# A change to a kernel

A Trainium2 kernel in raw Bass. Each change is traced through the code before it is run; then its result is given, and at the end why.

## The inputs

The reference program's inputs, by name, type and shape:

~~~text
x: float32 [3125, 256]
src: int32 [50000]
dst: int32 [50000]
edge_attr_18: float32 [50000, 18]
edge_type_16: int32 [50000]
L0_gnn_Wqkv: float32 [256, 512]
L0_gnn_bqkv: float32 [512]
L0_gnn_Wk_rpe: float32 [18, 128]
L0_gnn_bk_rpe: float32 [128]
L0_gnn_Wq_rpe: float32 [18, 128]
L0_gnn_bq_rpe: float32 [128]
L1_gnn_relvectors: float32 [16, 256]
L1_gnn_w_ih: float32 [768, 256]
L1_gnn_w_hh: float32 [768, 256]
L1_gnn_b_ih: float32 [768]
L1_gnn_b_hh: float32 [768]
~~~

## The kernel

This version passes the check below. Parts that the changes do not touch are left out, as marked.

~~~python
from contextlib import ExitStack, contextmanager
import concourse.bass as bass
import numpy as np
from concourse import mybir
ALU = mybir.AluOpType
ACT = mybir.ActivationFunctionType
AX_X = mybir.AxisListType.X
F32 = mybir.dt.float32
BF16 = mybir.dt.bfloat16
I32 = mybir.dt.int32
P = 128
N, E = 3125, 50000
DIM, H, D, RP, NREL = 256, 16, 8, 18, 16
DH = H * D
NT = -(-N // P)
NPAD = NT * P
LAST = N - (NT - 1) * P
EP, EC = 125, 400
G = 8
TWO = 2 * G
J = -(-((E + NT * (P - 1)) // P) // TWO) * TWO
EPAD = E + P
SCALE = D ** -0.5
BIG = 1e30
SKIP = float(1 << 17)
REC = 24
C_ONE, C_SRC, C_DST, C_TYPE, C_RANK = 18, 19, 20, 21, 22
# ... lines 28 to 33 left out
def chunks(engine, count, body):
    with engine.Fori(0, count // body) as n:
        yield engine.snap(n * body)
def makers(nc, ctx, stage):
    sems = []
    def give_back():
        nc.clear_and_free_semaphores(sems)
        nc.all_engine_barrier()
    def sem(name):
        sems.append(nc.alloc_semaphore(f"{stage}_{name}"))
        return sems[-1]
    ctx.callback(give_back)
    return (lambda name, shape, dt: ctx.enter_context(nc.sbuf_tensor(f"{stage}_{name}", shape, dt)),
            lambda name, shape, dt: ctx.enter_context(nc.psum_tensor(f"{stage}_{name}", shape, dt)), sem)
class Shared:
    pass
def constants(nc, s, sb):
    s.iota = sb("iota", [P, P], F32)
    s.iota_b = sb("iota_b", [P, P], BF16)
    s.pcol = sb("pcol", [P, 1], F32)
    s.before = sb("before", [P, P], F32)
    s.after = sb("after", [P, P], F32)
# ... lines 56 to 66 stand in the diff
        hiTi = [sb(f"hiTi{k}", [100, E // 100], I32) for k in range(2)]
        hiTf = [sb(f"hiTf{k}", [100, E // 100], F32) for k in range(2)]
# ... lines 69 to 76 stand in the diff
            def _(sp):
                for k, name in enumerate(("src", "dst", "type")):
# ... lines 79 to 85 stand in the diff
                sp.wait_ge(hi_out, 2)
                for k in range(2):
                    sp.dma_start(s.hiT[k].rearrange("(a b) -> a b", a=100), hiTf[k][:, :]).then_inc(pads, 16)
                sp.wait_ge(pads, 64)
            @block.gpsimd
            def _(pool):
                pool.iota(iota_i[:, :], pattern=[[1, P]], base=0, channel_multiplier=0).then_inc(iotas, 1)
                pool.iota(pcol_i[:, :], pattern=[[0, 1]], base=0, channel_multiplier=1).then_inc(iotas, 1)
                for t in (s.ident, s.before, s.after):
                    pool.memset(t[:, :], 0.0 if t is s.ident else 1.0).then_inc(filled, 1)
# ... lines 96 to 98 left out
                pool.affine_select(out=s.before[:, :], in_=s.before[:, :], compare_op=ALU.is_gt, fill=0.0,
                                   base=0, pattern=[[-1, P]], channel_multiplier=1).then_inc(filled, 1)
# ... lines 101 to 109 stand in the diff
                dve.memset(pad[:, DIM + DH + C_DST:DIM + DH + C_DST + 1], -1.0).then_inc(base_done, 1)
                dve.memset(s.ones[:, :], 1.0).then_inc(dve_done, 1)
                dve.memset(s.rec[:, :, C_ONE:C_ONE + 1], 1.0).then_inc(dve_done, 1)
                dve.memset(s.rec[:, :, REC - 1:REC], 0.0).then_inc(dve_done, 1)
                dve.memset(s.eps[:, 0:1], EPS_NORM).then_inc(dve_done, 1)
                dve.wait_ge(iotas, 2)
                dve.tensor_copy(s.iota[:, :], iota_i[:, :]).then_inc(dve_done, 1)
                dve.tensor_copy(s.iota_b[:, :], iota_i[:, :]).then_inc(dve_done, 1)
                dve.tensor_copy(s.pcol[:, :], pcol_i[:, :]).then_inc(dve_done, 1)
                dve.wait_ge(filled, 4)
                dve.tensor_copy(s.ident_b[:, :], s.ident[:, :]).then_inc(dve_done, 1)
# ... lines 121 to 126 left out
                dve.wait_ge(loads, 48)
                for k in range(2):
                    dve.tensor_scalar(tmp[2 * k][:, :], ints[k][:, :], 7, None, ALU.arith_shift_right).then_inc(dve_done, 1)
                    dve.tensor_scalar(tmp[2 * k + 1][:, :], ints[k][:, :], 127, None, ALU.bitwise_and).then_inc(dve_done, 1)
# ... lines 131 to 144 stand in the diff
        wide = sb("wide", [NT, 3, P], F32)
        gone = sb("gone", [NT, J], F32)
        iotaj_i = sb("iotaj_i", [P, J], I32)
        iotaj = sb("iotaj", [P, J], F32)
        fl = sb("fl", [P, 2, J], F32)
# ... lines 150 to 156 stand in the diff
            def _(pool):
# ... lines 158 to 166 stand in the diff
            def _(dve):
                n = [0]
                def link(ins):
# ... lines 170 to 176 stand in the diff
                link(dve.tensor_scalar(small_i[:, 1:2], small_i[:, 0:1], 7, None, ALU.arith_shift_right))
                link(dve.tensor_copy(nch, small_i[:, 1:2]))
                link(dve.tensor_tensor_scan(incl[:, :], s.ones[0:NT, :], count[:, :], 0.0, ALU.mult, ALU.add))
# ... lines 180 to 186 stand in the diff
                link(dve.tensor_scalar(gone[:, :], iotaj[0:NT, :], cend, None, ALU.is_ge))
                link(dve.tensor_scalar(small[:, 6:7], nch, -float(P), n_t, ALU.mult, ALU.add))
                link(dve.memset(wide[:, 0, :], 1.0))
                link(dve.tensor_scalar(wide[:, 1, :], s.ones[0:NT, :], small[:, 6:7], None, ALU.mult))
                dve.wait_ge(sums, 3)
                link(dve.tensor_scalar(s.base[k][:, :], pt, float(P), None, ALU.mult))
                link(dve.tensor_scalar(fl[:, 0, :], pt, float(NT - 1), None, ALU.min))
                link(dve.tensor_copy(s.tile_of[k][:, :], fl[0:1, 0, :]))
                link(dve.tensor_scalar(fl[:, 1, :], iotaj[:, :], float(P), None, ALU.mult))
# ... lines 196 to 324 stand in the diff
        out = [sb(f"rec_out{q}", [EP, REC], F32) for q in range(G)]
        at = sb("rec_at", [EP, G], I32)
        copied, idx_copied = sem("copied"), sem("idx_copied")
        scattered = [sem(f"rec_scattered{q}") for q in range(G)]
        with nc.Block() as block:
            @block.vector
            def _(dve):
                with chunks(dve, EC, G) as i:
                    for q in range(G):
                        dve.wait_ge(scattered[q], i * 2 + 16)
                        dve.tensor_copy(out[q][:, :], s.rec[:, bass.ds(i + q, 1), :]).then_inc(copied, 1)
                        dve.tensor_copy(at[:, q:q + 1], s.place[:, bass.ds(i + q, 1)]).then_inc(idx_copied, 1)
            @block.gpsimd
            def _(pool):
                for q in range(G):
                    pool.dma_start(out[q][:, :], s.recs[E:E + EP, :]).then_inc(scattered[q], 16)
                with chunks(pool, EC, G) as i:
                    for q in range(G):
                        pool.wait_ge(copied, i + q + 1)
                        pool.wait_ge(idx_copied, i + q + 1)
                        pool.sem_inc(s.pool_passed, 1)
                        pool.indirect_dma_start(
                            out=s.recs, out_offset=bass.IndirectOffsetOnAxis(ap=at[:, q:q + 1], axis=0),
# ... lines 348 to 413 stand in the diff
        psT = [pb(f"psT{a}", [P, 2 * 512], BF16) for a in range(2)]
        psV = [pb(f"psV{a}", [P, 512], F32) for a in range(4)]
        rec = sb("rec_in", [P, 2, G, REC], F32)
# ... lines 417 to 429 left out
        with nc.Block() as block:
            @block.sync
            def _(sp):
                first = [sp.alloc_register(f"rows_first{q}") for q in range(G)]
                with chunks(sp, J, TWO) as i:
                    for half in range(2):
                        g = i + half * G
                        sp.load(first, s.start_of[1][0:1, bass.ds(g, G)])
                        sp.wait_ge(rec_free, g + G)
                        for q in range(G):
                            at = sp.snap(first[q], min_val=0, max_val=E)
                            sp.dma_start(rec[:, half, q, :], s.recs[bass.ds(at, P), :]).then_inc(rec_in[half], 16)
# ... lines 442 to 528 left out
def stage_scores(nc, s, io):
    with ExitStack() as ctx:
        sb, pb, sem = makers(nc, ctx, "scores")
# ... lines 532 to 543 left out
        w_in, kept, rel_made, low_made = sem("w_in"), sem("kept"), sem("rel_made"), sem("low_made")
# ... lines 545 to 547 left out
        with nc.Block() as block:
# ... lines 549 to 599 left out
            def _(pe):
# ... lines 601 to 604 left out
                with chunks(pe, J, TWO) as i:
                    for half in range(2):
# ... lines 607 to 617 left out
                        for q in range(G):
# ... lines 619 to 622 left out
                            pe.matmul(psQ[q % 4][:, 0:2 * DH], aT[:, q, :], Wr[:, :], start=True, stop=False,
                                      skip_group_check=True)
# ... lines 625 to 647 left out
def stage_softmax(nc, s):
    L = NG * P
    with ExitStack() as ctx:
        sb, pb, sem = makers(nc, ctx, "softmax")
        ps = [pb(f"sm_ps{a}", [P, 512], F32) for a in range(6)]
# ... lines 653 to 655 left out
        key = sb("keyrow", [P, L + 1], F32)
# ... lines 657 to 670 left out
        step, handed, pe_step, masked, key_rows = sem("step"), sem("handed"), sem("pe_step"), sem("masked"), sem("key_rows")
# ... lines 672 to 680 left out
                def link(ins):
                    n[0] += 1
                    ins.then_inc(step, 1)
                    dve.wait_ge(step, n[0])
# ... lines 685 to 761 left out
            def _(act):
                for g in range(NG):
                    act.wait_ge(sc_turned, g + 1)
                    act.activation(sc[:, g * P:(g + 1) * P], ps[2 + g % 2][:, 0:P], ACT.Copy).then_inc(sc_evicted, 1)
                act.wait_ge(handed, 8)
                for g in range(NG):
                    act.activation(sc[:, g * P:(g + 1) * P], sc[:, g * P:(g + 1) * P], ACT.Exp).then_inc(exps, 1)
                for g in range(NG):
                    act.wait_ge(ex_turned, g + 1)
                    act.activation(s.score[:, :, :].rearrange("p (b g) h -> p b g h", g=NG)[:, :, g, :],
                                   ps[g % 2][:, 0:P].rearrange("p (b h) -> p b h", h=H), ACT.Copy).then_inc(ex_evicted, 1)
# ... lines 773 to 805 left out
        sb, pb, sem = makers(nc, ctx, "attend")
        ps = [pb(f"att_ps{a}", [P, 512], F32) for a in range(4)]
# ... lines 808 to 811 left out
        weighted, copied, oh_made, summed, added, zeroed = (sem("weighted"), sem("copied"), sem("oh_made"),
                                                            sem("summed"), sem("added"), sem("zeroed"))
        with nc.Block() as block:
            @block.sync
            def _(sp):
                first = [sp.alloc_register(f"att_first{q}") for q in range(G)]
                with chunks(sp, J, TWO) as i:
                    for half in range(2):
                        g = i + half * G
                        sp.load(first, s.start_of[0][0:1, bass.ds(g, G)])
                        sp.wait_ge(weighted, g + G)
                        for q in range(G):
                            at = sp.snap(first[q], min_val=0, max_val=E)
                            sp.dma_start(val[:, half, q, :], s.rows[bass.ds(at, P), 0:DIM]).then_inc(val_in[half], 16)
# ... lines 826 to 839 left out
            def _(act):
                with chunks(act, J, TWO) as i:
                    for half in range(2):
                        g = i + half * G
                        act.wait_ge(summed, g + G)
                        act.activation(msg[:, half, :, DIM:UW], s.score[:, bass.ds(g, G), :], ACT.Copy).then_inc(copied, G)
# ... lines 846 to 882 left out
        sb, pb, sem = makers(nc, ctx, "norm")
# ... lines 884 to 890 left out
        x_in, step, normed, rooted, stored = sem("x_in"), sem("step"), sem("normed"), sem("rooted"), sem("stored")
        full = NT - 1
        with nc.Block() as block:
            @block.sync
            def _(sp):
                sp.wait_ge(step, 1)
                sp.dma_start(x[:, 0:full, :], io["x"][0:full * P, :].rearrange("(t p) f -> p t f", p=P)).then_inc(x_in, 16)
                sp.dma_start(x[0:LAST, full, :], io["x"][full * P:N, :]).then_inc(x_in, 16)
                sp.wait_ge(normed, NT)
                sp.dma_start(s.h_dram[0:full * P, :].rearrange("(t p) f -> p t f", p=P), s.h[:, 0:full, :]).then_inc(stored, 16)
                sp.dma_start(s.h_dram[full * P:N, :], s.h[0:LAST, full, :]).then_inc(stored, 16)
                sp.wait_ge(stored, 32)
            @block.scalar
            def _(act):
                act.wait_ge(step, 5)
                act.activation(std[:, :], mv[:, :, 1], ACT.Sqrt, bias=s.eps[:, 0:1]).then_inc(rooted, 1)
# ... lines 907 to 909 left out
                def link(ins):
                    n[0] += 1
                    ins.then_inc(step, 1)
                    dve.wait_ge(step, n[0])
# ... lines 914 to 938 left out
def stage_neighbours(nc, s):
    with ExitStack() as ctx:
        sb, pb, sem = makers(nc, ctx, "neighbours")
        ps = [pb(f"nb_ps{a}", [P, 512], F32) for a in range(4)]
# ... lines 943 to 946 left out
        idx_made, typed, oh_made, summed, added, zeroed = (sem("idx_made"), sem("typed"), sem("oh_made"),
# ... lines 948 to 1004 left out
def stage_gru(nc, s, io, out):
    with ExitStack() as ctx:
        sb, pb, sem = makers(nc, ctx, "gru")
# ... lines 1008 to 1028 left out
        loads, c_turned, cT_made, turned, T_made = sem("loads"), sem("c_turned"), sem("cT_made"), sem("turned"), sem("T_made")
        gates, gates_n, sig, tanh_done, rooted = sem("gates"), sem("gates_n"), sem("sig"), sem("tanh_done"), sem("rooted")
        step = sem("step")
        stored = [sem(f"stored{a}") for a in range(4)]
        S = 9
        with nc.Block() as block:
# ... lines 1035 to 1049 left out
            def _(pe):
                pe.wait_ge(loads, 16 * 7)
                def prepare(t):
# ... lines 1053 to 1115 left out
            def _(dve):
                n = [0]
                def link(ins):
                    n[0] += 1
                    ins.then_inc(step, 1)
                    dve.wait_ge(step, n[0])
                for t in range(NT):
# ... lines 1123 to 1131 left out
                    dve.tensor_tensor(w2[:, b, :], w1[:, b, :], s.h[:, t, :], ALU.add).then_inc(s.sum_made2, 1)
# ... lines 1133 to 1137 left out
                    if t >= 4:
                        dve.wait_ge(stored[t % 4], 16 * (t // 4))
                    link(dve.tensor_scalar(y[:, t % 4, :], w2[:, b, :], mv[:, b, 0:1], rstd[:, b:b + 1],
                                           ALU.subtract, ALU.mult))
def build(nc, io, out, upto=99):
# ... lines 1143 to 1145 left out
    s.recs = dram("recs", (EPAD, REC), F32)
    s.h_dram = dram("h_rows", (N, DIM), F32)
    s.hiT = [dram(f"hiT{k}", (E,), F32) for k in range(2)]
    s.hiT2 = [a.rearrange("(c p) -> c p", p=EP) for a in s.hiT]
    with ExitStack() as ctx:
        sb = lambda n, sh, dt: ctx.enter_context(nc.sbuf_tensor(n, sh, dt))
        constants(nc, s, sb)
        s.sum_made = ctx.enter_context(nc.semaphore("sum_made"))
        s.pool_passed = ctx.enter_context(nc.semaphore("pool_passed"))
        s.sum_made2 = ctx.enter_context(nc.semaphore("sum_made2"))
# ... lines 1156 to 1186 stand in the diff
            s.acc = sbl("acc", [P, NT, UW], F32)
            stage_attend(nc, s)
# ... lines 1189 to 1192 left out
def kernel(x, src, dst, edge_attr_18, edge_type_16, L0_gnn_Wqkv, L0_gnn_bqkv, L0_gnn_Wk_rpe, L0_gnn_bk_rpe,
# ... lines 1194 to 1212 left out
    io = {name: nc.dram_tensor(f"in_{name}", a.shape, mybir.dt.from_np(a.dtype), kind="ExternalInput").ap()
# ... lines 1214 to 1218 left out
~~~

## The check

Each version is built for the chip and then run in the instruction-level simulator with its race detector on. The run must end, and the outputs must be finite and agree with the reference within bounds. A version can fail by a data race, a semaphore race, a deadlock, NaN or inf, wrong values, a read of memory that it has not written, or a refusal by the build. The simulator fills memory that was never written with NaN and refuses most reads of bytes that still belong to an earlier tile.

## Change 1, to the kernel above

~~~diff
--- before.py
+++ after.py
@@ -56,11 +56,12 @@
     s.ident = sb("ident", [P, P], F32)
     s.ident_b = sb("ident_b", [P, P], BF16)
     s.ones = sb("ones", [P, P], F32)
+    s.negp = sb("negp", [P, 1], F32)
     s.eps = sb("eps", [P, 2], F32)
 def stage_constants(nc, s, io):
     with ExitStack() as ctx:
         sb, pb, sem = makers(nc, ctx, "constants")
-        attr = sb("attr_in", [EP, EC * RP], F32)
+        attr = s.tab[0:EP, :, :, :].rearrange("p a b c -> p (a b c)")[:, 0:2 * EC * RP].bitcast(F32)
         ints = [sb(f"ints{k}", [EP, EC], I32) for k in range(3)]
         tmp = [sb(f"shifted{k}", [EP, EC], I32) for k in range(4)]
         keysT = [sb(f"keysT{k}", [100, E // 100], I32) for k in range(2)]
@@ -69,8 +70,13 @@
         iota_i = sb("iota_i", [P, P], I32)
         pcol_i = sb("pcol_i", [P, 1], I32)
         pad = sb("pad", [P, ROW], F32)
+        following = sb("following", [EP, EC], I32)
+        drop = sb("drop", [EP, EC], F32)
+        most = sb("most", [EP, 1], F32)
+        ps_most = pb("ps_most", [P, 512], F32)
         loads, loaded_attr, loadedT = sem("loads"), sem("loaded_attr"), sem("loadedT")
         iotas, filled, base_done, dve_done = sem("iotas"), sem("filled"), sem("base_done"), sem("dve_done")
+        next_in, flag_step, most_turned = sem("next_in"), sem("flag_step"), sem("most_turned")
         pads, hi_out, attr_done = sem("pads"), sem("hi_out"), sem("attr_done")
         with nc.Block() as block:
             @block.sync
@@ -79,7 +85,11 @@
                     sp.dma_start(ints[k][:, :], io[name]).then_inc(loads, 16)
                 for k, name in enumerate(("srcT", "dstT")):
                     sp.dma_start(keysT[k][:, :], io[name].rearrange("(a b) c -> a (b c)", a=100)).then_inc(loadedT, 16)
-                sp.dma_start(attr[:, :], io["attr"]).then_inc(loaded_attr, 16)
+                dst_flat = io["dst"].rearrange("p c -> (p c)")
+                sp.wait_ge(flag_step, 1)
+                sp.dma_start(following[0:EP - 1, :], dst_flat[1:1 + (EP - 1) * EC].rearrange("(p c) -> p c", c=EC)).then_inc(next_in, 16)
+                sp.dma_start(following[EP - 1:EP, 0:EC - 1], io["dst"][EP - 1:EP, 1:EC]).then_inc(next_in, 16)
+                sp.dma_start(attr, io["attr"]).then_inc(loaded_attr, 16)
                 sp.wait_ge(base_done, 3)
                 sp.dma_start(s.rows[E:EPAD, :], pad[:, :]).then_inc(pads, 16)
                 sp.dma_start(s.recs[E:EPAD, :], pad[:, DIM + DH:ROW]).then_inc(pads, 16)
@@ -101,9 +111,14 @@
                 pool.affine_select(out=s.after[:, :], in_=s.after[:, :], compare_op=ALU.is_gt, fill=0.0,
                                    base=0, pattern=[[1, P]], channel_multiplier=-1).then_inc(filled, 1)
                 pool.wait_ge(loaded_attr, 16)
-                pool.tensor_copy(s.rec[:, :, 0:RP], attr[:, :].rearrange("p (c k) -> p c k", k=RP)).then_inc(attr_done, 1)
+                pool.tensor_copy(s.rec[:, :, 0:RP], attr.rearrange("p (c k) -> p c k", k=RP)).then_inc(attr_done, 1)
+            @block.tensor
+            def _(pe):
+                pe.wait_ge(flag_step, 4)
+                pe.transpose(ps_most[0:1, 0:EP], most[:, :], s.ident[0:EP, 0:EP]).then_inc(most_turned, 1)
             @block.vector
             def _(dve):
+                dve.memset(following[:, EC - 1:EC], N).then_inc(flag_step, 1)
                 dve.memset(pad[:, :], 0.0).then_inc(base_done, 1)
                 dve.wait_ge(base_done, 1)
                 dve.memset(pad[:, DIM + DH + C_SRC:DIM + DH + C_SRC + 1], -1.0).then_inc(base_done, 1)
@@ -131,14 +146,24 @@
                     dve.tensor_copy(s.key[k][:, :], ints[k][:, :]).then_inc(dve_done, 1)
                 for k, c in enumerate((C_SRC, C_DST, C_TYPE)):
                     dve.tensor_copy(s.rec[:, :, c], ints[k][:, :]).then_inc(dve_done, 1)
+                dve.wait_ge(next_in, 32)
+                dve.tensor_copy(drop[:, :], following[:, :]).then_inc(flag_step, 1)
                 dve.wait_ge(dve_done, 19)
+                dve.wait_ge(flag_step, 2)
+                dve.tensor_tensor(drop[:, :], s.key[1][:, :], drop[:, :], ALU.subtract).then_inc(flag_step, 1)
+                dve.wait_ge(flag_step, 3)
+                dve.tensor_reduce(most[:, :], drop[:, :], AX_X, ALU.max).then_inc(flag_step, 1)
+                dve.wait_ge(most_turned, 1)
+                dve.tensor_reduce(s.most_drop[:, :], ps_most[0:1, 0:EP], AX_X, ALU.max).then_inc(flag_step, 1)
+                dve.wait_ge(flag_step, 5)
+                dve.tensor_scalar(s.unsorted[:, :], s.most_drop[:, :], 0.0, None, ALU.is_gt).then_inc(flag_step, 1)
                 for k in range(2):
                     dve.tensor_copy(s.hi[k][:, :], tmp[2 * k][:, :]).then_inc(dve_done, 1)
                     dve.tensor_copy(s.lo[k][:, :], tmp[2 * k + 1][:, :]).then_inc(dve_done, 1)
-def stage_schedule(nc, s, k, hist_ps, psum):
+def stage_schedule(nc, s, k):
     with ExitStack() as ctx:
         sb, pb, sem = makers(nc, ctx, f"schedule{k}")
-        count = sb("count", [NT, P], F32)
+        psum = [pb(f"sums{a}", [P, 512], F32) for a in range(3)]
         incl = sb("incl", [NT, P], F32)
         small = sb("small", [NT, 8], F32)
         small_i = sb("small_i", [NT, 2], I32)
@@ -150,7 +175,8 @@
         step = sem("step")
         iota_made = sem("iota_made")
         sums = sem("sums")
-        pre, pt, pst = psum[1][0:NT, 0:2], psum[2][:, 0:J], psum[3][:, 0:J]
+        count = s.count[k]
+        pre, pt, pst = psum[0][0:NT, 0:2], psum[1][:, 0:J], psum[2][:, 0:J]
         n_t, nch, t0, c0, cend = (small[:, a:a + 1] for a in range(5))
         with nc.Block() as block:
             @block.gpsimd
@@ -158,9 +184,9 @@
                 pool.iota(iotaj_i[:, :], pattern=[[1, J]], base=0, channel_multiplier=0).then_inc(iota_made, 1)
             @block.tensor
             def _(pe):
-                pe.wait_ge(step, 7)
+                pe.wait_ge(step, 6)
                 pe.matmul(pre, s.after[0:NT, 0:NT], small[:, 0:2], start=True, stop=True).then_inc(sums, 1)
-                pe.wait_ge(step, 16)
+                pe.wait_ge(step, 15)
                 pe.matmul(pt, wide[:, 0, :], gone[:, :], start=True, stop=True).then_inc(sums, 1)
                 pe.matmul(pst, wide[:, 1, :], gone[:, :], start=True, stop=True).then_inc(sums, 1)
             @block.vector
@@ -170,7 +196,6 @@
                     n[0] += 1
                     ins.then_inc(step, 1)
                     dve.wait_ge(step, n[0])
-                link(dve.tensor_copy(count[:, :], hist_ps[0:NT, 0:P]))
                 link(dve.tensor_reduce(n_t, count[:, :], AX_X, ALU.add))
                 link(dve.tensor_scalar(small[:, 5:6], n_t, float(P - 1), None, ALU.add))
                 link(dve.tensor_copy(small_i[:, 0:1], small[:, 5:6]))
@@ -180,7 +205,7 @@
                 dve.wait_ge(sums, 1)
                 link(dve.tensor_copy(small[:, 2:4], pre))
                 link(dve.tensor_tensor(incl[:, :], incl[:, :], count[:, :], ALU.subtract))
-                link(dve.tensor_scalar(s.start[:, :], incl[:, :], t0, None, ALU.add))
+                link(dve.tensor_scalar(s.start[k][:, :], incl[:, :], t0, None, ALU.add))
                 link(dve.tensor_tensor(cend, c0, nch, ALU.add))
                 dve.wait_ge(iota_made, 1)
                 link(dve.tensor_copy(iotaj[:, :], iotaj_i[:, :]))
@@ -196,129 +221,217 @@
                 link(dve.tensor_tensor(fl[:, 1, :], fl[:, 1, :], pst, ALU.add))
                 link(dve.tensor_scalar(fl[:, 1, :], fl[:, 1, :], float(E), None, ALU.min))
                 link(dve.tensor_copy(s.start_of[k][:, :], fl[0:1, 1, :]))
-def stage_rank(nc, s, io, k):
-    keyT = io[("srcT", "dstT")[k]]
-    with ExitStack() as ctx:
-        sb, pb, sem = makers(nc, ctx, f"rank{k}")
-        psum = [pb(f"rank_ps{a}", [P, 512], F32) for a in range(6)]
-        hist = psum[0]
-        Lr = sb("Lr", [EP, G, P], BF16)
-        Hr = sb("Hr", [EP, G, NT], BF16)
+def stage_count_project(nc, s, io):
+    K = EC // NT
+    with ExitStack() as ctx:
+        sb, pb, sem = makers(nc, ctx, "count")
+        hist = [pb(f"hist{k}", [P, 512], F32) for k in range(2)]
+        ps = pb("proj", [P, 512], F32)
+        Lr = [sb(f"Lr{k}", [EP, K, P], BF16) for k in range(2)]
+        Hr = [sb(f"Hr{k}", [EP, K, NT], BF16) for k in range(2)]
         zero = sb("zero", [EP, P], BF16)
-        counted, lo_made, hi_made, zeroed = sem("counted"), sem("lo_made"), sem("hi_made"), sem("zeroed")
+        xT = s.scores_or_h[:, 0:2 * NPAD].rearrange("p (a n) -> p a n", a=2)
+        W = sb("Wqkv", [P, 2, 512], F32)
+        b = sb("bqkv", [1, 512], F32)
+        xt = sb("x_tile", [P, 2, P], F32)
+        full = sb("full", [P, 512], F32)
+        rest = sb("rest", [P, 512], F32)
+        counted = [sem(f"counted{k}") for k in range(2)]
+        lo_made = [sem(f"lo_made{k}") for k in range(2)]
+        hi_made = [sem(f"hi_made{k}") for k in range(2)]
+        zeroed, ended, kept, loads = sem("zeroed"), sem("ended"), sem("kept"), sem("loads")
+        made, scaled, copied, x_cut = sem("made"), sem("scaled"), sem("copied"), sem("x_cut")
+        top, mid, sub1, sub2 = sem("top"), sem("mid"), sem("sub1"), sem("sub2")
         with nc.Block() as block:
+            @block.sync
+            def _(sp):
+                for a in range(2):
+                    sp.dma_start(xT[:, a, 0:N], io["xT"][a * P:(a + 1) * P, :]).then_inc(loads, 16)
+                    w = io["Wqkv"][a * P:(a + 1) * P, :]
+                    sp.dma_start(W[:, a, 0:DIM], w[:, 2 * DH:]).then_inc(loads, 16)
+                    sp.dma_start(W[:, a, DIM:DIM + DH], w[:, DH:2 * DH]).then_inc(loads, 16)
+                    sp.dma_start(W[:, a, DIM + DH:], w[:, 0:DH]).then_inc(loads, 16)
+                sp.dma_start(b[:, 0:DIM], io["bqkv"][:, 2 * DH:]).then_inc(loads, 16)
+                sp.dma_start(b[:, DIM:DIM + DH], io["bqkv"][:, DH:2 * DH]).then_inc(loads, 16)
+                sp.dma_start(b[:, DIM + DH:], io["bqkv"][:, 0:DH]).then_inc(loads, 16)
             @block.vector
             def _(dve):
                 dve.memset(zero[:, :], 0.0).then_inc(zeroed, 1)
-                dve.sem_inc(counted, G)
-                with chunks(dve, EC, G) as i:
-                    dve.wait_ge(counted, i + G)
-                    dve.tensor_tensor(Hr[:, :, :], s.iota[0:EP, None, 0:NT].to_broadcast([EP, G, NT]),
-                                      s.hi[k][:, bass.ds(i, G), None].to_broadcast([EP, G, NT]),
-                                      ALU.is_equal).then_inc(hi_made, G)
-                    for q in range(G):
-                        dve.tensor_scalar(Lr[:, q, :], s.iota_b[0:EP, :], s.lo[k][:, bass.ds(i + q, 1)], None,
-                                          ALU.is_equal).then_inc(lo_made, 1)
+                dve.memset(xT[:, :, N:NPAD], 0.0).then_inc(zeroed, 1)
+                dve.sem_inc(made, 1)
+                dve.wait_ge(loads, 16 * 11)
+                dve.wait_ge(zeroed, 2)
+                with dve.Fori(0, NT) as t:
+                    i = dve.snap(t * K)
+                    dve.wait_ge(made, t + 1)
+                    dve.tensor_copy(xt[:, :, :], xT[:, :, bass.ds(t * P, P)]).then_inc(x_cut, 1)
+                    for k in range(2):
+                        dve.wait_ge(counted[k], i + K)
+                        dve.tensor_tensor(Hr[k][:, :, :], s.iota[0:EP, None, 0:NT].to_broadcast([EP, K, NT]),
+                                          s.hi[k][:, bass.ds(i, K), None].to_broadcast([EP, K, NT]),
+                                          ALU.is_equal).then_inc(hi_made[k], K)
+                        for q in range(K):
+                            dve.tensor_scalar(Lr[k][:, q, :], s.iota_b[0:EP, :], s.lo[k][:, bass.ds(i + q, 1)], None,
+                                              ALU.is_equal).then_inc(lo_made[k], 1)
+                dve.wait_ge(ended, 1)
+                for k in range(2):
+                    dve.tensor_copy(s.count[k][:, :], hist[k][0:NT, 0:P]).then_inc(kept, 1)
             @block.tensor
             def _(pe):
-                pe.wait_ge(zeroed, 1)
-                pe.matmul(hist[0:NT, 0:P], zero[:, 0:NT], zero[:, :], start=True, stop=False, skip_group_check=True)
-                with chunks(pe, EC, G) as i:
-                    pe.wait_ge(hi_made, i + G)
-                    for q in range(G):
-                        pe.wait_ge(lo_made, i + q + 1)
-                        pe.matmul(hist[0:NT, 0:P], Hr[:, q, :], Lr[:, q, :], start=False, stop=False,
-                                  skip_group_check=True).then_inc(counted, 1)
-        stage_schedule(nc, s, k, hist, psum)
-        keyb = sb("keyb", [P, G, EP], I32)
-        hib = sb("hib", [32, G, EP], F32)
-        HT = sb("HT", [NT, G, EP], F32)
+                pe.wait_ge(zeroed, 2)
+                for k in range(2):
+                    pe.matmul(hist[k][0:NT, 0:P], zero[:, 0:NT], zero[:, :], start=True, stop=False, skip_group_check=True)
+                    pe.sem_inc(counted[k], K)
+                pe.wait_ge(loads, 16 * 11)
+                with pe.Fori(0, NT) as t:
+                    pe.wait_ge(copied, t + 1)
+                    pe.wait_ge(scaled, t + 1)
+                    pe.wait_ge(x_cut, t + 1)
+                    for a in range(2):
+                        pe.matmul(ps[:, :], xt[:, a, :], W[:, a, :], start=(a == 0), stop=False,
+                                  skip_group_check=True)
+                    pe.matmul(ps[:, :], s.ones[0:1, :], b[:, :], start=False, stop=True,
+                              skip_group_check=True).then_inc(made, 1)
+                    i = pe.snap(t * K)
+                    for k in range(2):
+                        pe.wait_ge(hi_made[k], i + K)
+                        for q in range(K):
+                            pe.wait_ge(lo_made[k], i + q + 1)
+                            pe.matmul(hist[k][0:NT, 0:P], Hr[k][:, q, :], Lr[k][:, q, :], start=False, stop=False,
+                                      skip_group_check=True).then_inc(counted[k], 1)
+                pe.matmul(hist[1][0:NT, 0:P], zero[:, 0:NT], zero[:, :], start=False, stop=True,
+                          skip_group_check=True).then_inc(ended, 1)
+            @block.scalar
+            def _(act):
+                act.sem_inc(copied, 1)
+                act.sem_inc(scaled, 1)
+                with act.Fori(0, NT) as t:
+                    act.wait_ge(made, t + 2)
+                    act.wait_ge(sub1, t + 1)
+                    act.activation(full[:, 0:384], ps[:, 0:384], ACT.Copy).then_inc(copied, 1)
+                    act.activation(full[:, 384:512], ps[:, 384:512], ACT.Copy, scale=SCALE).then_inc(scaled, 1)
+                    act.wait_ge(copied, t + 2)
+                    act.wait_ge(scaled, t + 2)
+                    act.activation(s.tab[:, bass.ds(t, 1), 0, :], full[:, None, :], ACT.Copy).then_inc(top, 1)
+                    act.wait_ge(sub1, t + 2)
+                    act.activation(s.tab[:, bass.ds(t, 1), 1, :], rest[:, None, :], ACT.Copy).then_inc(mid, 1)
+            @block.gpsimd
+            def _(pool):
+                pool.sem_inc(sub1, 1)
+                pool.sem_inc(sub2, 1)
+                with pool.Fori(0, NT) as t:
+                    pool.wait_ge(top, t + 1)
+                    pool.wait_ge(sub2, t + 1)
+                    pool.tensor_tensor(rest[:, None, :], full[:, None, :], s.tab[:, bass.ds(t, 1), 0, :], ALU.subtract).then_inc(sub1, 1)
+                    pool.wait_ge(mid, t + 1)
+                    pool.tensor_tensor(s.tab[:, bass.ds(t, 1), 2, :], rest[:, None, :], s.tab[:, bass.ds(t, 1), 1, :],
+                                       ALU.subtract).then_inc(sub2, 1)
+def stage_rank(nc, s, io, k):
+    keyT = io[("srcT", "dstT")[k]]
+    with ExitStack() as ctx:
+        sb, pb, sem = makers(nc, ctx, f"rank{k}")
+        hist = pb("hist", [P, 512], F32)
+        look = [pb(f"look{a}", [P, 512], F32) for a in range(4)]
+        Lr = sb("Lr", [EP, TWO, P], BF16)
+        Hr = sb("Hr", [EP, 2, G, NT], BF16)
+        same = sb("same", [EP, G, EP], BF16)
+        keyb = sb("keyb", [P, 2, G, EP], I32)
+        hib = sb("hib", [32, 2, G, EP], F32)
+        off = sb("off", [NT, G, EP], F32)
+        HT = sb("HT", [NT, 2, G, EP], F32)
         snap = sb("snap", [NT, G, P], F32)
         junk = sb("junk", [EP, 2, P], F32)
-        within = sb("within", [EP, EC], F32)
-        ahead = sb("ahead", [EP, EC], F32)
-        key_in = [sem(f"key_in{q}") for q in range(G)]
-        hi_in = [sem(f"hi_in{q}") for q in range(G)]
-        lo2, hi2, counted2, primed = sem("lo2"), sem("hi2"), sem("counted2"), sem("primed")
-        hT_made, snapped, looked, read_ahead = sem("hT_made"), sem("snapped"), sem("looked"), sem("read_ahead")
-        compared, ranked = sem("compared"), sem("ranked")
+        key_in = [sem(f"key_in{a}") for a in range(2)]
+        hi_in = [sem(f"hi_in{a}") for a in range(2)]
+        lo_made, hi_made, counted, primed = sem("lo_made"), sem("hi_made"), sem("counted"), sem("primed")
+        off_made, hT_made, snapped, looked, ranked = sem("off_made"), sem("hT_made"), sem("snapped"), sem("looked"), sem("ranked")
+        compared, negated = sem("compared"), sem("negated")
         with nc.Block() as block:
             @block.sync
             def _(sp):
-                with chunks(sp, EC, G) as i:
-                    for q in range(G):
-                        sp.wait_ge(compared, i + q + 1)
-                        sp.dma_start(keyb[:, q, :], keyT[bass.ds(i + q, 1), :].to_broadcast([P, EP])).then_inc(key_in[q], 16)
-                        sp.wait_ge(hT_made, i + q + 1)
-                        sp.dma_start(hib[:, q, :], s.hiT2[k][bass.ds(i + q, 1), :].to_broadcast([32, EP])).then_inc(hi_in[q], 16)
-            @block.gpsimd
-            def _(pool):
-                pool.sem_inc(hT_made, G)
-                with chunks(pool, EC, G) as i:
-                    for q in range(G):
-                        pool.wait_ge(hi_in[q], i * 2 + 16)
-                        pool.wait_ge(looked, i + q + 1)
-                        pool.sem_inc(s.pool_passed, 1)
-                        pool.tensor_scalar(HT[:, q, :], hib[0:NT, q, :], s.pcol[0:NT, :], None,
-                                           ALU.is_equal).then_inc(hT_made, 1)
+                with chunks(sp, EC, TWO) as i:
+                    for half in range(2):
+                        g = i + half * G
+                        sp.wait_ge(compared, g + G)
+                        sp.dma_start(keyb[:, half, :, :], keyT[None, bass.ds(g, G), :].to_broadcast([P, G, EP])).then_inc(key_in[half], 16)
+                        sp.wait_ge(hT_made, g + G)
+                        sp.dma_start(hib[:, half, :, :], s.hiT2[k][None, bass.ds(g, G), :].to_broadcast([32, G, EP])).then_inc(hi_in[half], 16)
             @block.scalar
             def _(act):
+                act.sem_inc(hT_made, TWO)
                 act.wait_ge(primed, 1)
-                with chunks(act, EC, G) as i:
-                    for q in range(G):
-                        act.wait_ge(counted2, i + q + G)
-                        act.wait_ge(looked, i + q + 1)
-                        act.activation(snap[:, q, :], hist[0:NT, 0:P], ACT.Copy).then_inc(snapped, 1)
+                act.wait_ge(negated, 1)
+                with chunks(act, EC, TWO) as i:
+                    for half in range(2):
+                        g = i + half * G
+                        act.wait_ge(hi_in[half], i + 16)
+                        act.wait_ge(hT_made, g + TWO)
+                        act.activation(off[:, :, :], hib[0:NT, half, :, :], ACT.Square, bias=s.negp[0:NT, :]).then_inc(off_made, G)
+                        act.wait_ge(off_made, g + G)
+                        act.wait_ge(looked, g + G)
+                        act.activation(HT[:, half, :, :], off[:, :, :], ACT.Relu, bias=s.ones[0:NT, 0:1], scale=-1.0).then_inc(hT_made, G)
+                        for q in range(G):
+                            act.wait_ge(counted, g + q + TWO)
+                            act.wait_ge(looked, g + q + 1 + G)
+                            act.activation(snap[:, q, :], hist[0:NT, 0:P], ACT.Copy).then_inc(snapped, 1)
             @block.tensor
             def _(pe):
-                pe.matmul(hist[0:NT, 0:P], s.ident[0:NT, 0:NT], s.start[:, :], start=True, stop=False,
+                pe.matmul(hist[0:NT, 0:P], s.ident[0:NT, 0:NT], s.start[k][:, :], start=True, stop=False,
                           skip_group_check=True).then_inc(primed, 1)
-                pe.sem_inc(looked, G)
-                with chunks(pe, EC, G) as i:
-                    for q in range(G):
-                        pe.wait_ge(snapped, i + q + 1)
-                        if q == 0:
-                            pe.wait_ge(hi2, i + G)
-                        pe.wait_ge(lo2, i + q + 1)
-                        pe.matmul(hist[0:NT, 0:P], Hr[:, q, :], Lr[:, q, :], start=False, stop=False,
-                                  skip_group_check=True).then_inc(counted2, 1)
-                        pe.wait_ge(hT_made, i + q + 1 + G)
-                        pe.wait_ge(read_ahead, i + q + 1)
-                        pe.matmul(psum[1 + q % 4][0:EP, 0:P], HT[:, q, :], snap[:, q, :], start=True,
-                                  stop=True).then_inc(looked, 1)
+                pe.sem_inc(looked, TWO)
+                with chunks(pe, EC, TWO) as i:
+                    for half in range(2):
+                        g = i + half * G
+                        for q in range(G):
+                            pe.wait_ge(snapped, g + q + 1)
+                            if q == 0:
+                                pe.wait_ge(hi_made, g + G)
+                                pe.wait_ge(hT_made, g + G + TWO)
+                            pe.wait_ge(lo_made, g + q + 1)
+                            pe.matmul(hist[0:NT, 0:P], Hr[:, half, q, :], Lr[:, half * G + q, :], start=False, stop=False,
+                                      skip_group_check=True).then_inc(counted, 1)
+                            pe.wait_ge(ranked, g + q + 1)
+                            pe.matmul(look[q % 4][0:EP, 0:P], HT[:, half, q, :], snap[:, q, :], start=True,
+                                      stop=False, skip_group_check=True)
+                            pe.wait_ge(compared, g + q + 1 + TWO)
+                            pe.matmul(look[q % 4][0:EP, 0:P], same[:, q, :], Lr[:, half * G + q, :], start=False,
+                                      stop=True, skip_group_check=True).then_inc(looked, 1)
             @block.vector
             def _(dve):
-                dve.sem_inc(counted2, G)
-                dve.sem_inc(compared, G)
-                dve.sem_inc(read_ahead, 4)
-                with chunks(dve, EC, G) as i:
-                    dve.wait_ge(counted2, i + G)
-                    dve.tensor_tensor(Hr[:, :, :], s.iota[0:EP, None, 0:NT].to_broadcast([EP, G, NT]),
-                                      s.hi[k][:, bass.ds(i, G), None].to_broadcast([EP, G, NT]),
-                                      ALU.is_equal).then_inc(hi2, G)
-                    for q in range(G):
-                        dve.tensor_scalar(Lr[:, q, :], s.iota_b[0:EP, :], s.lo[k][:, bass.ds(i + q, 1)], None,
-                                          ALU.is_equal).then_inc(lo2, 1)
-                    for q in range(G):
-                        dve.wait_ge(key_in[q], i * 2 + 16)
-                        dve.wait_ge(compared, i + q + G)
-                        dve.scalar_tensor_tensor(out=junk[:, 0, 0:EP], in0=keyb[0:EP, q, :],
-                                                 scalar=s.key[k][:, bass.ds(i + q, 1)], in1=s.before[0:EP, 0:EP],
-                                                 op0=ALU.is_equal, op1=ALU.mult,
-                                                 accum_out=within[:, bass.ds(i + q, 1)]).then_inc(compared, 1)
-                        dve.wait_ge(looked, i + q + 1 + G)
-                        dve.wait_ge(read_ahead, i + q + 4)
-                        dve.scalar_tensor_tensor(out=junk[:, 1, :], in0=s.iota[0:EP, :],
-                                                 scalar=s.lo[k][:, bass.ds(i + q, 1)],
-                                                 in1=psum[1 + q % 4][0:EP, 0:P],
-                                                 op0=ALU.is_equal, op1=ALU.mult,
-                                                 accum_out=ahead[:, bass.ds(i + q, 1)]).then_inc(read_ahead, 1)
-                dve.wait_ge(compared, EC + G)
-                dve.wait_ge(read_ahead, EC + 4)
+                dve.tensor_scalar(s.negp[:, :], s.pcol[:, :], -1.0, None, ALU.mult).then_inc(negated, 1)
+                dve.sem_inc(counted, TWO)
+                dve.sem_inc(compared, TWO)
+                dve.sem_inc(ranked, 4)
+                with chunks(dve, EC, TWO) as i:
+                    for half in range(2):
+                        g = i + half * G
+                        dve.wait_ge(looked, g + G)
+                        dve.tensor_tensor(Hr[:, half, :, :], s.iota[0:EP, None, 0:NT].to_broadcast([EP, G, NT]),
+                                          s.hi[k][:, bass.ds(g, G), None].to_broadcast([EP, G, NT]),
+                                          ALU.is_equal).then_inc(hi_made, G)
+                        dve.wait_ge(key_in[half], i + 16)
+                        def prepare(q):
+                            dve.tensor_scalar(Lr[:, half * G + q, :], s.iota_b[0:EP, :], s.lo[k][:, bass.ds(g + q, 1)], None,
+                                              ALU.is_equal).then_inc(lo_made, 1)
+                            dve.wait_ge(looked, g + q + 1 + G)
+                            dve.scalar_tensor_tensor(out=same[:, q, :], in0=keyb[0:EP, half, q, :],
+                                                     scalar=s.key[k][:, bass.ds(g + q, 1)], in1=s.after[0:EP, 0:EP],
+                                                     op0=ALU.is_equal, op1=ALU.mult).then_inc(compared, 1)
+                        for q in range(4):
+                            prepare(q)
+                        for q in range(G):
+                            if q + 4 < G:
+                                prepare(q + 4)
+                            dve.wait_ge(looked, g + q + 1 + TWO)
+                            dve.wait_ge(ranked, g + q + 3)
+                            dve.scalar_tensor_tensor(out=junk[:, q % 2, :], in0=s.iota[0:EP, :],
+                                                     scalar=s.lo[k][:, bass.ds(g + q, 1)],
+                                                     in1=look[q % 4][0:EP, 0:P],
+                                                     op0=ALU.is_equal, op1=ALU.mult,
+                                                     accum_out=s.place[:, bass.ds(g + q, 1)]).then_inc(ranked, 1)
                 if k == 0:
-                    dve.tensor_tensor(s.rec[:, :, C_RANK], within[:, :], ahead[:, :], ALU.add).then_inc(ranked, 1)
-                else:
-                    dve.tensor_tensor(s.place[:, :], within[:, :], ahead[:, :], ALU.add).then_inc(ranked, 1)
+                    dve.wait_ge(ranked, EC + 4)
+                    dve.tensor_copy(s.rec[:, :, C_RANK], s.place[:, :]).then_inc(ranked, 1)
 def stage_sort_records(nc, s):
     with ExitStack() as ctx:
         sb, pb, sem = makers(nc, ctx, "sort_records")
@@ -348,66 +461,16 @@
                             in_=out[q][:, :], in_offset=None).then_inc(scattered[q], 16)
                 for q in range(G):
                     pool.wait_ge(scattered[q], 16 * (EC // G) + 16)
-def stage_project(nc, s, io):
-    with ExitStack() as ctx:
-        sb, pb, sem = makers(nc, ctx, "project")
-        ps = [pb(f"proj{a}", [P, 512], F32) for a in range(2)]
-        xT = sb("xT", [P, 2, NPAD], F32)
-        W = sb("Wqkv", [P, 2, 512], F32)
-        b = sb("bqkv", [1, 512], F32)
-        full = sb("full", [P, 2, 512], F32)
-        rest = sb("rest", [P, 2, 512], F32)
-        rest2 = sb("rest2", [P, 2, 512], F32)
-        loads, zeroed = sem("loads"), sem("zeroed")
-        made, scaled, copied = sem("made"), sem("scaled"), sem("copied")
-        top, mid, sub1, sub2 = sem("top"), sem("mid"), sem("sub1"), sem("sub2")
+def stage_store_records(nc, s):
+    with ExitStack() as ctx:
+        sb, pb, sem = makers(nc, ctx, "store_records")
+        stored = sem("stored")
         with nc.Block() as block:
             @block.sync
             def _(sp):
-                for a in range(2):
-                    sp.dma_start(xT[:, a, 0:N], io["xT"][a * P:(a + 1) * P, :]).then_inc(loads, 16)
-                    w = io["Wqkv"][a * P:(a + 1) * P, :]
-                    sp.dma_start(W[:, a, 0:DIM], w[:, 2 * DH:]).then_inc(loads, 16)
-                    sp.dma_start(W[:, a, DIM:DIM + DH], w[:, DH:2 * DH]).then_inc(loads, 16)
-                    sp.dma_start(W[:, a, DIM + DH:], w[:, 0:DH]).then_inc(loads, 16)
-                sp.dma_start(b[:, 0:DIM], io["bqkv"][:, 2 * DH:]).then_inc(loads, 16)
-                sp.dma_start(b[:, DIM:DIM + DH], io["bqkv"][:, DH:2 * DH]).then_inc(loads, 16)
-                sp.dma_start(b[:, DIM + DH:], io["bqkv"][:, 0:DH]).then_inc(loads, 16)
-            @block.tensor
-            def _(pe):
-                pe.wait_ge(loads, 16 * 11)
-                pe.wait_ge(zeroed, 1)
-                for t in range(NT):
-                    if t >= 2:
-                        pe.wait_ge(copied, t - 1)
-                        pe.wait_ge(scaled, t - 1)
-                    for a in range(2):
-                        pe.matmul(ps[t % 2][:, :], xT[:, a, t * P:(t + 1) * P], W[:, a, :], start=(a == 0), stop=False)
-                    pe.matmul(ps[t % 2][:, :], s.ones[0:1, :], b[:, :], start=False, stop=True).then_inc(made, 1)
-            @block.scalar
-            def _(act):
-                for t in range(NT):
-                    act.wait_ge(made, t + 1)
-                    if t >= 2:
-                        act.wait_ge(top, t - 1)
-                        act.wait_ge(sub1, t - 1)
-                    act.activation(full[:, t % 2, 0:384], ps[t % 2][:, 0:384], ACT.Copy).then_inc(copied, 1)
-                    act.activation(full[:, t % 2, 384:512], ps[t % 2][:, 384:512], ACT.Copy, scale=SCALE).then_inc(scaled, 1)
-                    act.wait_ge(copied, t + 1)
-                    act.wait_ge(scaled, t + 1)
-                    act.activation(s.tab[:, t, 0, :], full[:, t % 2, :], ACT.Copy).then_inc(top, 1)
-                    act.wait_ge(sub1, t + 1)
-                    act.activation(s.tab[:, t, 1, :], rest[:, t % 2, :], ACT.Copy).then_inc(mid, 1)
-            @block.vector
-            def _(dve):
-                dve.memset(xT[:, :, N:NPAD], 0.0).then_inc(zeroed, 1)
-                for t in range(NT):
-                    dve.wait_ge(top, t + 1)
-                    if t >= 2:
-                        dve.wait_ge(sub2, t - 1)
-                    dve.tensor_tensor(rest[:, t % 2, :], full[:, t % 2, :], s.tab[:, t, 0, :], ALU.subtract).then_inc(sub1, 1)
-                    dve.wait_ge(mid, t + 1)
-                    dve.tensor_tensor(s.tab[:, t, 2, :], rest[:, t % 2, :], s.tab[:, t, 1, :], ALU.subtract).then_inc(sub2, 1)
+                sp.dma_start(s.recs[0:E, :].rearrange("(p c) k -> p (c k)", p=EP),
+                             s.rec[:, :, :].rearrange("p c k -> p (c k)")).then_inc(stored, 16)
+                sp.wait_ge(stored, 16)
 def stage_rows(nc, s):
     with ExitStack() as ctx:
         sb, pb, sem = makers(nc, ctx, "rows")
@@ -1156,31 +1219,41 @@
         s.tile_of = [sb(f"tile_of{k}", [1, J], I32) for k in range(2)]
         s.start_of = [sb(f"start_of{k}", [1, J], I32) for k in range(2)]
         s.base = [sb(f"base{k}", [P, J], F32) for k in range(2)]
-        with ExitStack() as early:
-            sbe = lambda n, sh, dt: early.enter_context(nc.sbuf_tensor(n, sh, dt))
-            s.start = sbe("start", [NT, P], F32)
-            s.rec = sbe("rec", [EP, EC, REC], F32)
-            s.place = sbe("place", [EP, EC], F32)
-            s.key = [sbe(f"key{k}", [EP, EC], F32) for k in range(2)]
-            s.hi = [sbe(f"hi{k}", [EP, EC], F32) for k in range(2)]
-            s.lo = [sbe(f"lo{k}", [EP, EC], F32) for k in range(2)]
-            stage_constants(nc, s, io)
-            stage_rank(nc, s, io, 0)
-            stage_rank(nc, s, io, 1)
-            stage_sort_records(nc, s)
         s.relD = sb("relD", [P, J], F32)
         s.src_of = sb("src_of", [P, J], I32)
         s.type_of = sb("type_of", [P, J], F32)
-        s.h = sb("h", [P, NT, DIM], F32)
+        s.scores_or_h = sb("scores_or_h", [P, J * H], F32)
+        s.score = s.scores_or_h[:, :].rearrange("p (j h) -> p j h", h=H)
+        s.h = s.scores_or_h[:, 0:NT * DIM].rearrange("p (t d) -> p t d", d=DIM)
         with ExitStack() as layer0:
             sbl = lambda n, sh, dt: layer0.enter_context(nc.sbuf_tensor(n, sh, dt))
             s.relS = sbl("relS", [P, J], F32)
             s.validS = sbl("validS", [P, J], F32)
             s.src_key = sbl("src_key", [P, J], F32)
-            s.score = sbl("score", [P, J, H], F32)
             with ExitStack() as tables:
                 s.tab = tables.enter_context(nc.sbuf_tensor("tab", [P, NT, 3, 512], BF16))
-                stage_project(nc, s, io)
+                with ExitStack() as early:
+                    sbe = lambda n, sh, dt: early.enter_context(nc.sbuf_tensor(n, sh, dt))
+                    s.start = [sbe(f"start{k}", [NT, P], F32) for k in range(2)]
+                    s.rec = sbe("rec", [EP, EC, REC], F32)
+                    s.most_drop = sbe("most_drop", [1, 1], F32)
+                    s.unsorted = sbe("unsorted", [1, 1], I32)
+                    s.count = [sbe(f"count{k}", [NT, P], F32) for k in range(2)]
+                    s.place = sbe("place", [EP, EC], F32)
+                    s.key = [sbe(f"key{k}", [EP, EC], F32) for k in range(2)]
+                    s.hi = [sbe(f"hi{k}", [EP, EC], F32) for k in range(2)]
+                    s.lo = [sbe(f"lo{k}", [EP, EC], F32) for k in range(2)]
+                    stage_constants(nc, s, io)
+                    stage_count_project(nc, s, io)
+                    stage_schedule(nc, s, 0)
+                    stage_schedule(nc, s, 1)
+                    stage_rank(nc, s, io, 0)
+                    unsorted = nc.values_load(s.unsorted[0:1, 0:1], min_val=0, max_val=1)
+                    with nc.If(unsorted):
+                        stage_rank(nc, s, io, 1)
+                        stage_sort_records(nc, s)
+                    with nc.Else():
+                        stage_store_records(nc, s)
                 stage_rows(nc, s)
                 stage_scores(nc, s, io)
             stage_softmax(nc, s)
~~~

### Trace

1. The diff in order.
   - Constants: adds `s.negp`. `attr` becomes an F32 bitcast view of `s.tab`.
   - Constants: adds `following`, `drop`, `most`, `ps_most` and semaphores `next_in`, `flag_step`, `most_turned`, which compute `s.unsorted`.
   - Schedule: loses its histogram copy, reads `s.count[k]`, uses 3 PSUM banks, and its waits go 7→6 and 16→15.
   - `stage_count_project`: new; merges histograms and projection, on five engines.
   - `stage_rank`: rewritten with half-batches, `same`, `off`, `look`, and with `s.place` written directly.
   - `stage_project` goes; `stage_store_records` arrives.
   - `build`: nests `early` inside `tables`, aliases score and h in `scores_or_h`, and adds `nc.If`/`nc.Else`.

2. Sizes. NT = 25, NPAD = 3200, K = 16, TWO = 16. For J: 53175 // 128 = 415, rounded up to 416. `scores_or_h` holds 416·16 = 6656 floats; xT needs 2·3200 = 6400 and h needs 25·256 = 6400, so both views fit. `attr` takes 14400 of 38400 bf16 elements, which is 7200 floats = EC·RP.

3. Is `following` raced? `dve.memset(following[:, EC - 1:EC], N)` brings `flag_step` to 1, `sp.wait_ge(flag_step, 1)` precedes both DMAs, and `dve.wait_ge(next_in, 32)` takes both full counts. Row p receives flat[1+400p ...]; row 124 keeps N only in column 399. Each byte is written before the read.

4. Flag chain. The copy to `drop` gives `flag_step` 2, the subtract 3, the reduce 4. Each reader waits, and `wait_ge(dve_done, 19)` covers `s.key[1]`. The PE waits for 4 and transposes [125,1] to [1,125]. Is `s.ident` ready? DVE passed `wait_ge(filled, 4)` earlier, so the order reaches PE through `flag_step`. The two last DVE instructions wait on `most_turned` and on 5. Closed.

5. Attr in `s.tab`: the pool reads it behind `loaded_attr` 16. The next writer of `tab` is `act.activation(s.tab[...])` in a later stage, with `nc.all_engine_barrier()` in `give_back` between. No overlap.

6. `stage_count_project`, t = 0. DVE sets `made` to 1, cuts `xt` (`x_cut` 1), passes `counted[k]` ≥ 16 on PE's own `sem_inc`, and makes Hr and 16 Lr. PE passes `copied` 1, `scaled` 1 and `x_cut` 1; the bias matmul brings `made` to 2. ACT passes `made` 2 and `sub1` 1, then brings `copied` and `scaled` to 2 and `top` to 1. Pool brings `sub1` to 2, ACT brings `mid` to 1, pool brings `sub2` to 2.
   At t = 1 ACT rewrites `full` after `sub1` 2, which pool posts only after `top` 1, so both old reads are over. Pool rewrites `rest` after `mid` 1 and `sub2` 2. PE rewrites `ps` after `copied` 2 and `scaled` 2.
   At t = 24 DVE waits for `made` 25 and `counted` 400, which are 24 projections + 1 and 384 matmuls + 16. `made` mixes two engines, yet PE's first increment follows `x_cut`, itself after DVE's `sem_inc`. No cycle appears.

7. Is hist[0] complete at the copy? `ended` is attached to a later matmul, and the Trainium skill (the TensorE page) states that matmuls complete in program order. Closed.

8. Schedule counts. Links before the first PE matmul: reduce, add, int copy, shift, `nch`, scan = 6. Then copy 7, subtract 8, start 9, cend 10, iotaj 11, gone 12, small 13, wide0 14, wide1 15. Both waits match.

9. Rank, first trips. `hT_made`, `looked`, `counted` and `compared` start at 16, `ranked` at 4. ACT at g = 0 passes `hi_in[0]` 16 and `hT_made` 16, writes HT and brings it to 24, which is PE's `g + G + TWO`. Snap q = 0 needs `counted` 16; PE then counts to 17 and snap 1 may go. At g = 8, snap 0 needs `looked` 17, meaning lookup 0 is done. Middle i = 208: `hi_in[0]` ≥ 224 = 16·14, the fourteenth DMA. Last g = 392: PE's final `looked` is 416, equal to `392 + 7 + 1 + 16`. Lr slots are reused after `looked` ≥ g + 8, which covers the lookup 16 earlier. `junk` is guarded by `ranked` g + q + 3. The order holds.

10. Is there room for everything alive during rank? `early` now lies inside `tables`, so `tab`, `scores_or_h`, the layer-0 arrays and all of `early` coexist. Bytes per partition, using printed allocations only:
    - constants: 5 at 512 (iota, before, after, ident, ones), 2 at 256, plus 4 + 4 + 8 = 3088.
    - `tile_of`, `start_of`, `base`: 6·1664 = 9984.
    - `relD`, `src_of`, `type_of`: 4992. `scores_or_h`: 26624.
    - `relS`, `validS`, `src_key`: 4992. `tab`: 25·3·512·2 = 76800.
    - early: start 1024, rec 38400, count 1024, two scalars 8, place 1600, key, hi and lo 9600 = 51656.
    Sum: 178136.

11. Rank's own: Lr 16·128·2 = 4096, Hr 800, same 2000, keyb 2·8·125·4 = 8000, hib 8000 (a 32-partition tile still reserves those bytes everywhere), off 4000, HT 8000, snap 4096, junk 1024. Sum 40016. Together 178136 + 40016 = 218152 bytes.

12. Against which limit? The Trainium skill's SBUF page gives 224 KiB active per partition and about 208 KiB usable after the 16 KiB descriptor scratch, that is 212992. The sum is 5160 over; omitted lines can only add. It would fit only if the scratch were not reserved (229376). The other stages fit: constants adds about 28.5 KB (206.7 KB), count about 21.3 KB. Before the change, rank ran without `tab`, `scores_or_h` and the layer-0 arrays, so nothing in the passing version shows 218 KB to be available.

13. The branch: `s.unsorted` is loaded after rank 0's barrier, and each arm writes `s.recs`. How the builder treats `nc.Else()` and blocks within it is not settled by the printed lines.

14. Weighing. The semaphore traces close. The space sum exceeds usable SBUF whatever the schedule, and it is met while `stage_rank` allocates for k = 0, before any run. The forecast is a refusal at build for lack of SBUF, the remaining doubt being whether the scratch is held back in full.

Verdict before the run: the build refuses it (chance of passing: 20 in 100).

### Result

The version was refused by the build.

~~~text
AssertionError: ran out of SBUF while allocating tensor rank0_HT (dt.float32[25, 2, 8, 125]); need 8000B, have 7648B (base=221696, top=229344)
  line 1289, in kernel: build(nc, io, out)
  line 1250, in build: stage_rank(nc, s, io, 0)
  line 341, in stage_rank: HT = sb("HT", [NT, 2, G, EP], F32)
  line 46, in <lambda>: return (lambda name, shape, dt: ctx.enter_context(nc.sbuf_tensor(f"{stage}_{name}", shape, dt)),
~~~

## Trying a fix

Steps 10 to 12 found this: `tab`, `scores_or_h` and all of `early` coexist with rank's own tiles. The message shows it at `rank0_HT`: 8000B needed, 7648B left between base 221696 and top 229344. `snap` and `junk` need 5120 more, so the shortfall is 5472 bytes.

~~~diff
--- before.py
+++ after.py
@@ -339,5 +339,5 @@
         hib = sb("hib", [32, 2, G, EP], F32)
         off = sb("off", [NT, G, EP], F32)
-        HT = sb("HT", [NT, 2, G, EP], F32)
+        HT = s.scores_or_h[0:NT, 0:2 * G * EP].rearrange("p (a g e) -> p a g e", a=2, g=G)
         snap = sb("snap", [NT, G, P], F32)
         junk = sb("junk", [EP, 2, P], F32)
~~~

`HT` takes 2000 of the 6656 floats of `scores_or_h`, whose `xT` contents are dead after `stage_count_project` and its closing barrier. With `snap` and `junk` rank then ends at 221696 + 5120 = 226816, 2528 below the top. The later writers of score and h come behind rank's barrier. The semaphore counts stay the same. The remaining doubt is the runtime branch with whole stages inside it, and the broadcast loads, none of which the build had reached. Chance of passing: 68 in 100.

The patched version passed the check.

The patched version passed, so the build found room for all stages and both arms of the branch were accepted; it was not run on a chip. The patch cures the fault: 8000 bytes move into storage that is idle during `stage_rank`, with no added wait. It gives up no overlap and no part of the change, but ties `stage_rank` to `s.scores_or_h` being idle. The run does not show which arm was taken.

## Why change 1 failed

Everything allocated in open scopes has to fit below the builder's top together. The working limit is the one that the Trainium skill's SBUF page gives, the active bytes of a partition less the descriptor scratch. Before the change the `early` scope closed before `tab`, `h`, `score` and the layer-0 and `rel` arrays were allocated, so `stage_rank` never shared SBUF with them.

On a chip. The build refuses this version, so no program exists and nothing reaches a chip.

The trace in hindsight. The forecast was right, and steps 10 to 12 decided it. Their sums recount correctly: 178136 + 40016 = 218152, against 212992, is 5160 over. The message implies 312 more, namely 280 bytes not in the printed sum and a top 32 bytes below 229376. The result settles the doubt in step 12 over "if the scratch were not reserved": the room was not there, and the gap of 16664 bytes between the base and the printed sum likely holds the 16384-byte scratch. Step 13 left `nc.Else()` open; this build stopped earlier, in `stage_rank(nc, s, io, 0)`, so its message says nothing of the arms. The patched version leaves them alone, and it passed.

To carry over. When a change nests one allocation scope inside another, add up in bytes everything alive at the largest stage, against 224 KiB less the 16 KiB descriptor scratch, and do the sum for each stage in the scope.
